# A change to a kernel

A Trainium2 kernel in Tile for eight cores. Each change is traced through the code before it is run; then its result is given, and at the end why.

## The inputs

From the reference program:

~~~python
kernel_name = 'mk_seq_postln_d1_jaxref_r4_b59cee'
_drawn_inputs = setup_float32
def setup_float32(seed: int=0):
    np.random.seed(seed)
    _w = jnp.asarray
    def _L0_attn_setup():
        import jax, jax.numpy as jnp
        import numpy as np
        IN_FEATURES = 512
        HEAD_NUM = 64
        D = IN_FEATURES // HEAD_NUM
        SCALE = float(np.sqrt(D))
        key = jax.random.key(0)
        ks = jax.random.split(key, 9)
        F = IN_FEATURES
        x = jax.random.normal(ks[0], (4, 256, F), dtype=jnp.float32)
        w = lambda k: jax.random.normal(k, (F, F), dtype=jnp.float32) * 0.02
        b = lambda k: jax.random.normal(k, (F,), dtype=jnp.float32) * 0.01
        return {'x': x, 'Wq': w(ks[1]), 'bq': b(ks[2]), 'Wk': w(ks[3]), 'bk': b(ks[4]), 'Wv': w(ks[5]), 'bv': b(ks[6]), 'Wo': w(ks[7]), 'bo': b(ks[8])}
    _L0_attn_in = _L0_attn_setup()
    def _L0_ffn_setup():
        import jax, jax.numpy as jnp
        import numpy as np
        TOPK = 6
        CAP = 256
        ROUTE_SCALE = 1.0
        key = jax.random.key(0)
        k = jax.random.split(key, 6)
        B, T, C = (2, 512, 512)
        E, H, HS = (64, 64, 128)
        std = 0.01
        return {'x': jax.random.normal(k[0], (B, T, C), jnp.float32), 'w_gate': jax.random.normal(k[1], (C, E), jnp.float32) * std, 'w_shared_up': jax.random.normal(k[2], (C, 2 * HS), jnp.float32) * std, 'w_shared_down': jax.random.normal(k[3], (HS, C), jnp.float32) * std, 'w_up': jax.random.normal(k[4], (E, C, 2 * H), jnp.float32) * std, 'w_down': jax.random.normal(k[5], (E, H, C), jnp.float32) * std}
    _L0_ffn_in = _L0_ffn_setup()
    _d = {'L0_attn_x': _L0_attn_in['x'], 'L0_attn_Wq': _L0_attn_in['Wq'], 'L0_attn_bq': _L0_attn_in['bq'], 'L0_attn_Wk': _L0_attn_in['Wk'], 'L0_attn_bk': _L0_attn_in['bk'], 'L0_attn_Wv': _L0_attn_in['Wv'], 'L0_attn_bv': _L0_attn_in['bv'], 'L0_attn_Wo': _L0_attn_in['Wo'], 'L0_attn_bo': _L0_attn_in['bo'], 'L0_ffn_w_gate': _L0_ffn_in['w_gate'], 'L0_ffn_w_shared_up': _L0_ffn_in['w_shared_up'], 'L0_ffn_w_shared_down': _L0_ffn_in['w_shared_down'], 'L0_ffn_w_up': _L0_ffn_in['w_up'], 'L0_ffn_w_down': _L0_ffn_in['w_down']}
    _x0 = _d['L0_attn_x']
    _d['L0_attn_x'] = jax.random.normal(jax.random.fold_in(jax.random.key(0), 1), (1, 2048, 512), dtype=_x0.dtype)
    del _x0
    return _d
def setup_float32(seed=0):
    import zlib
    import numpy as np
    out = dict(_drawn_inputs(seed))
    spreads = {}
    factors = {'L0_attn_Wq': 8.0,
     'L0_attn_bq': 8.0,
     'L0_attn_Wk': 8.0,
     'L0_attn_bk': 8.0,
     'L0_attn_Wv': 7.693,
     'L0_attn_bv': 8.0,
     'L0_attn_Wo': 6.288,
     'L0_attn_bo': 5.907,
     'L0_ffn_w_gate': 8.0,
     'L0_ffn_w_shared_up': 8.0,
     'L0_ffn_w_shared_down': 8.0,
     'L0_ffn_w_up': 8.0,
     'L0_ffn_w_down': 8.0}
    for name, (base, spread) in spreads.items():
        noise = np.random.default_rng([zlib.crc32(name.encode()), seed]).standard_normal(out[name].shape)
        drawn = base * np.exp(spread * noise) if base else spread * noise
        out[name] = jnp.asarray(drawn.astype(out[name].dtype))
    for name, factor in factors.items():
        out[name] = (out[name] * factor).astype(out[name].dtype)
    return out
def setup_inputs():
    return {k: jnp.asarray(v).astype(jnp.bfloat16) for k, v in setup_float32(0).items()}
~~~

## The kernel

This version passes the check below. Parts that the changes do not touch are left out, as marked.

~~~python
import heapq
import numpy as np
import concourse.bass as bass
import concourse.tile as tile
from concourse import mybir
D = mybir.dt
ACT = mybir.ActivationFunctionType
ALU = mybir.AluOpType
AX = mybir.AxisListType
GROUPS = [list(range(8))]
PSUM = bass.MemoryType.PSUM
def input_shard_spec():
    c8 = ("core_a", "core_b", "hbm")
    return {
        "L0_attn_Wq": (None, c8),
        "L0_attn_Wk": (None, c8),
        "L0_attn_Wv": (None, c8),
        "L0_attn_bq": (c8,),
        "L0_attn_bk": (c8,),
        "L0_attn_bv": (c8,),
    }
class Task:
    def __init__(self, eng, dur, fn, deps, prio, acq, rel, lat):
        self.eng, self.dur, self.fn, self.prio = eng, dur, fn, prio
        self.deps = [d for d in deps if d is not None]
        self.acq, self.rel, self.lat = acq, rel, lat
        self.end = None
class Plan:
    SAME = {"DVE": 0.13, "ACT": 0.13, "PE": 0.0}
    def __init__(self, res):
        self.tasks = []
        self.res = {k: [0.0] * v for k, v in res.items()}
    def add(self, eng, dur, fn, deps=(), prio=0, acq=None, rel=(), lat=0.0):
        t = Task(eng, dur, fn, deps, prio, acq, rel, lat)
        self.tasks.append(t)
        return t
    def order(self):
        pending = list(self.tasks)
        free = {}
        out = []
        while pending:
            cand = {}
            for t in pending:
                if any(d.end is None for d in t.deps):
                    continue
                r = max([d.end + d.lat + (self.SAME.get(t.eng, 0.0) if d.eng == t.eng else 0.2) for d in t.deps], default=0.0)
                if t.acq is not None:
                    pool = self.res[t.acq]
                    if not pool:
                        continue
                    r = max(r, min(pool))
                cand.setdefault(t.eng, []).append((max(r, 0.0 if t.eng[0] == "*" else free.get(t.eng, 0.0)), t))
            best = None
            for eng, lst in cand.items():
                s0 = min(s for s, _ in lst)
                s, t = min(((s, t) for s, t in lst if s <= s0 + (0.25 if t.prio < 25 else 1e-9)), key=lambda p: p[1].prio)
                if best is None or s < best[0]:
                    best = (s, t)
            assert best is not None, "no runnable step"
            s, t = best
            if t.acq is not None:
                self.res[t.acq].remove(min(self.res[t.acq]))
            t.start, t.end = s, s + t.dur
            free[t.eng] = t.end
            for r in t.rel:
                self.res[r].append(t.end + 0.15)
            pending.remove(t)
            out.append(t)
        return out
def kernel(tc, ins, outs):
    nc = tc.nc
    x = ins["L0_attn_x"][0]
    out = outs[0][0]
    SC = float(1.0 / np.sqrt(8.0))
    ET = mybir.EngineType
    sel_np = np.zeros((64, 128), np.float32)
    for r in range(8):
        sel_np[r * 8 : r * 8 + r, :] = 1.0
    sel_dram = nc.inline_tensor(sel_np, name="sel_table")
    slot_np = np.tile(np.arange(32, dtype=np.float32)[None, :] - 200.0, (128, 1))
    slot_dram = nc.inline_tensor(slot_np, name="slot_table")
    from contextlib import ExitStack
    with ExitStack() as es:
        cp = es.enter_context(tc.tile_pool(name="const", bufs=1))
        ptp = es.enter_context(tc.tile_pool(name="ptp", bufs=7))
        sm = es.enter_context(tc.tile_pool(name="small", bufs=2))
        wk = es.enter_context(tc.tile_pool(name="work", bufs=1))
        psA = es.enter_context(tc.tile_pool(name="psA", bufs=2, space=PSUM))
        psB = es.enter_context(tc.tile_pool(name="psB", bufs=3, space=PSUM))
        psC = es.enter_context(tc.tile_pool(name="psC", bufs=1, space=PSUM))
        es.enter_context(tc.manual_schedule(engines={ET.PE, ET.Activation, ET.DVE}))
        def bank(dt=D.float32, shape=(128, 512)):
            return psB.tile(list(shape), dt, tag="bank", name="bank")
        def big():
            return psA.tile([128, 1024], D.float32, tag="big", name="big")
        def accb():
            return psC.tile([128, 512], D.float32, tag="acc", name="acc")
        P = Plan({"bank": 3, "big": 2, "acc": 1, "pt": 7, "or": 4, "xg": 4})
        xsrc = x.rearrange("(t p) f -> p t f", p=128)
        xn = []
        for c in range(8):
            t = wk.tile([128, 2, 512], D.bfloat16, tag="xn", bufs=8, name=f"xn{c}")
# ... lines 103 to 105 left out
        wqk = cp.tile([128, 4, 128], D.bfloat16, name="wqk")
        wv = cp.tile([128, 4, 64], D.bfloat16, name="wv")
        nc.scalar.dma_start(out=wqk[:, :, 64:128], in_=ins["L0_attn_Wq"].rearrange("(p k) n -> p k n", k=4))
        nc.scalar.dma_start(out=wqk[:, :, 0:64], in_=ins["L0_attn_Wk"].rearrange("(p k) n -> p k n", k=4))
        bqk_b = cp.tile([128, 1], D.bfloat16, name="bqk_b")
# ... lines 111 to 113 left out
        bv_c = cp.tile([128, 64], D.bfloat16, name="bv_c")
        nc.scalar.dma_start(out=bv_c[:], in_=ins["L0_attn_bv"].rearrange("(o n) -> o n", o=1).to_broadcast([128, 64]))
        bo_c = cp.tile([128, 512], D.bfloat16, name="bo_c")
        nc.scalar.dma_start(out=bo_c[:], in_=ins["L0_attn_bo"].rearrange("(o n) -> o n", o=1).to_broadcast([128, 512]))
        identb = cp.tile([128, 128], D.bfloat16, name="identb")
        nc.gpsimd.memset(identb[:], 1.0)
# ... lines 120 to 123 left out
        wsrc = cp.tile([128, 512], D.bfloat16, name="wsrc")
        nc.vector.memset(wsrc[:], 0.0)
        Q2 = wk.tile([128, 2048], D.float16, tag="Q2", name="Q2")
        K2 = wk.tile([128, 2048], D.float16, tag="K2", name="K2")
        KB = wk.tile([128, 2, 512], D.float16, tag="KB", name="KB")
        vaug = wk.tile([128, 16, 65], D.float16, name="vaug")
        nc.vector.memset(vaug[:, :, 64:65], 1.0)
        identf = cp.tile([128, 128], D.float32, name="identf")
        nc.gpsimd.tensor_copy(identf[:], identb[:])
        onesb = cp.tile([128, 128], D.bfloat16, name="onesb")
        nc.gpsimd.memset(onesb[:], 1.0)
        ltri = cp.tile([128, 128], D.bfloat16, name="ltri")
# ... lines 136 to 140 left out
        eps = cp.tile([128, 1], D.float32, name="eps")
        nc.gpsimd.memset(eps[:], 1e-5)
        zz = cp.tile([128, 64], D.float32, name="zz")
        nc.gpsimd.memset(zz[:], 0.0)
        magic = cp.tile([128, 1], D.float32, name="magic")
        nc.gpsimd.memset(magic[:], 1.5)
        bqk = cp.tile([128, 1], D.float32, name="bqk")
        bqs = cp.tile([128, 1], D.float32, name="bqs")
        G = {}
        T = {}
        def step(key, eng, dur, fn, deps=(), **kw):
            T[key] = P.add(eng, dur, fn, [T[d] for d in deps], **kw)
            return T[key]
        def pec(cols):
            return cols * 0.00051
        for c in range(8):
            step(("x", c), f"*x{c}", 3.0 + 0.8 * c, lambda: None)
        def bias_fn():
            nc.vector.tensor_copy(bqk[:], bqk_b[:])
            nc.vector.tensor_scalar_mul(bqs[:], bqk[:], SC)
# ... lines 161 to 164 left out
        KLP, VMP, VMB = 26, 20, "bank"
        EVS = {(0,0),(0,1),(1,0),(1,1),(2,0),(2,1),(3,0),(3,1)}
        def EVD(c, half):
            return (c, half) in EVS
        def tr_fn(c, half):
            if half == 0:
                xT[c] = wk.tile([128, 4, 512], D.bfloat16, tag="xT", bufs=4, name=f"xT{c}")
            pt = psA.tile([128, 2048], D.bfloat16, tag="big", name="big")
            for j in range(2):
                for kt in range(4):
                    nc.tensor.transpose(
                        pt[:, (j * 4 + kt) * 128 : (j * 4 + kt) * 128 + 128],
                        xn[2 * c + half][:, j, :].rearrange("p (a k) -> p k a", k=4)[:, kt, :],
                        identb[:],
                    )
            G["tr", c, half] = pt
        def ev_fn(c, half):
            dst = xT[c][:, :, half * 256 : half * 256 + 256].rearrange("p k (j a) -> p j k a", j=2)
            src = G["tr", c, half][:, 0:1024].rearrange("p (j k a) -> p j k a", j=2, k=4)
            if EVD(c, half):
                nc.vector.tensor_copy(dst, src)
            else:
                nc.scalar.copy(dst, src)
        def qk_fn(c):
            pq = G["qk", c] = bank()
            for kt in range(4):
                nc.tensor.matmul(pq[:], lhsT=wqk[:, kt, :], rhs=xT[c][:, kt, :], start=(kt == 0), stop=(kt == 3))
        def v_fn(c):
            pv = G["v", c] = bank() if VMB == "bank" else big()
            for j in range(4):
                for kt in range(4):
                    nc.tensor.matmul(
                        pv[:, j * 64 : j * 64 + 64],
                        lhsT=xT[c][:, kt, j * 128 : j * 128 + 128],
                        rhs=wv[:, kt, :],
                        start=(j == 0 and kt == 0),
                        stop=(j == 3 and kt == 3),
                        skip_group_check=True,
                    )
        def cs(c):
            return slice(512 * c, 512 * c + 512)
        def kev_fn(c):
            nc.scalar.activation(K2[0:64, cs(c)], G["qk", c][0:64, :], ACT.Identity, bias=bqk[0:64, :])
        def kb_fn(c):
            nc.gpsimd.tensor_copy(KB[64:128, c // 2, :], K2[0:64, cs(c)])
        def klo_fn(c):
            nc.vector.scalar_tensor_tensor(
                out=K2[64:128, cs(c)], in0=G["qk", c][0:64, :], scalar=bqk[0:64, :], in1=K2[0:64, cs(c)],
                op0=ALU.add, op1=ALU.subtract,
            )
        def one_fn(c):
            nc.gpsimd.memset(K2[96:97, cs(c)], 1.0)
        def qev_fn(c):
            nc.scalar.activation(Q2[64:128, cs(c)], G["qk", c][64:128, :], ACT.Identity, scale=SC, bias=bqs[64:128, :])
        def qd_fn(c):
            if c == 0:
                nc.vector.tensor_scalar(
                    out=Q2[0:64, cs(c)], in0=G["qk", c][64:128, :], scalar1=SC, scalar2=bqs[64:128, :],
                    op0=ALU.mult, op1=ALU.add,
                )
            else:
                nc.gpsimd.tensor_copy(Q2[0:64, cs(c)], Q2[64:128, cs(c)])
        def vev_fn(c):
            nc.scalar.copy(
                vaug[:, 4 * c : 4 * c + 4, 0:64], G["v", c][:, 0:256].rearrange("p (j f) -> p j f", j=4)
            )
        for c in range(4):
            for half in range(2):
                deps = [("x", 2 * c + half)]
                step(("tr", c, half), "PE", pec(1024), lambda c=c, h=half: tr_fn(c, h), deps, prio=10 + c, acq="big")
                on_dve = EVD(c, half)
                step(
                    ("ev", c, half), "DVE" if on_dve else "ACT", 0.6 if on_dve else 0.9,
                    lambda c=c, h=half: ev_fn(c, h), [("tr", c, half)], prio=10 + c, rel=["big"],
                )
            ev = [("ev", c, 0), ("ev", c, 1)]
# ... lines 241 to 243 left out
            if c == 0:
                step(("qd", c), "DVE", 0.6, lambda c=c: qd_fn(c), [("qev", c)], prio=10 + c)
            else:
                step(("qd", c), "POOL", 0.55, lambda c=c: qd_fn(c), [("qev", c)], prio=20 + c)
            step(
                ("klo", c), "DVE", 0.6, lambda c=c: klo_fn(c), [("kev", c), ("qd", c)], prio=KLP + c, rel=["bank"]
            )
            step(("one", c), "POOL", 0.3, lambda c=c: one_fn(c), [("klo", c)], prio=24 + c)
            if c % 2 == 1:
                step(("kb", c), "POOL", 0.55, lambda c=c: kb_fn(c), [("kev", c)], prio=19 + c)
        for c in range(4):
            ev = [("ev", c, 0), ("ev", c, 1)]
            step(("vm", c), "PE", 0.6, lambda c=c: v_fn(c), ev + ["wl", ("qk", 3)], prio=VMP + c, acq=VMB)
            step(("vev", c), "ACT", 0.3, lambda c=c: vev_fn(c), [("vm", c)], prio=VMP + c, rel=[VMB])
        def lw_fn():
            wo_b = wk.tile([128, 4, 512], D.bfloat16, tag="xT", bufs=4, name="wo_b")
            nc.sync.dma_start(out=wo_b[:], in_=ins["L0_attn_Wo"].rearrange("(k p) n -> p k n", p=128))
            wg_b = cp.tile([128, 4, 64], D.bfloat16, name="wg_b")
            nc.sync.dma_start(out=wg_b[:], in_=ins["L0_ffn_w_gate"].rearrange("(p k) n -> p k n", k=4))
            sel = cp.tile([8, 128], D.float32, name="sel")
            nc.sync.dma_start(out=sel[:], in_=sel_dram[bass.ds(pid * 8, 8), :])
            slotf = cp.tile([128, 32], D.float32, name="slotf")
            nc.sync.dma_start(out=slotf[:], in_=slot_dram[:, :])
            slotb = cp.tile([128, 32], D.bfloat16, name="slotb")
            nc.gpsimd.tensor_copy(slotb[:], slotf[:])
            G.update(slotb=slotb)
            xo = [cp.tile([128, 512], D.bfloat16, name=f"xo{h}") for h in range(2)]
            for h in range(2):
                nc.sync.dma_start(out=xo[h][:], in_=x[bass.ds(pid * 128 + h * 1024, 128), :])
            wsu = cp.tile([128, 4, 256], D.bfloat16, name="wsu")
            nc.sync.dma_start(out=wsu[:], in_=ins["L0_ffn_w_shared_up"].rearrange("(p k) n -> p k n", k=4))
            wsd = cp.tile([128, 512], D.bfloat16, name="wsd")
            nc.sync.dma_start(out=wsd[:], in_=ins["L0_ffn_w_shared_down"][:, :])
            wu, wd = [], []
            for g in range(8):
                t = cp.tile([128, 8, 4, 128], D.bfloat16, name=f"wu{g}")
# ... lines 280 to 283 left out
            for g in range(4):
                t = cp.tile([128, 8, 512], D.bfloat16, name=f"wd{g}")
# ... lines 286 to 290 left out
            wo = [wk.tile([128, 2, 512], D.float32r, tag="wo", bufs=2, name=f"wo{i}") for i in range(2)]
            for i in range(2):
                nc.gpsimd.tensor_copy(wo[i][:], wo_b[:, 2 * i : 2 * i + 2, :])
            wg = cp.tile([128, 4, 64], D.float32, name="wg")
            nc.gpsimd.tensor_copy(wg[:], wg_b[:])
            selb = cp.tile([8, 128], D.bfloat16, name="selb")
            nc.gpsimd.tensor_copy(selb[:], sel[:])
            xob = [cp.tile([128, 512], D.float32, name=f"xob{h}") for h in range(2)]
# ... lines 299 to 302 left out
        feats = [wk.tile([128, 8, 64], D.float32, tag="or", bufs=4, name=f"feats{h}") for h in range(2)]
        fr = [wk.tile([128, 8, 64], D.float32, tag="or", bufs=4, name=f"fr{h}") for h in range(2)]
        mx = cp.tile([128, 16, 2], D.float32, name="mx")
        P1E = 0
        CH = [(0, 2), (2, 3), (5, 3), (8, 3), (11, 3), (14, 2)]
        def p1_mm(j, u):
            ps = G["p1", j, u] = big()
            nc.tensor.matmul(
                ps[:, 0:512], lhsT=Q2[0:64, j * 128 : j * 128 + 128], rhs=K2[0:64, 1024 * u : 1024 * u + 512],
                start=True, stop=True,
            )
            nc.tensor.matmul(
                ps[:, 512:1024], lhsT=Q2[64:128, j * 128 : j * 128 + 128], rhs=KB[64:128, u, :],
                start=True, stop=True,
            )
        def p1_red(j, u):
            nc.vector.tensor_reduce(out=mx[:, j, u : u + 1], in_=G["p1", j, u][:], axis=AX.X, op=ALU.max)
# ... lines 320 to 326 left out
        def mr_red(c):
            j0, n = CH[c]
            G["m4", c] = sm.tile([128, 4], D.bfloat16, tag="m4", name="m4")
            nc.vector.tensor_reduce(out=G["m4", c][:, 0:n], in_=mx[:, j0 : j0 + n, :], axis=AX.X, op=ALU.max)
        def mr_tr(c):
            pm = G["pm", c] = bank(D.bfloat16, (128, 1024))
            for j in range(CH[c][1]):
                nc.tensor.transpose(pm[0:1, j * 128 : j * 128 + 128], G["m4", c][:, j : j + 1], identb[:])
        def mr_ev(c):
            j0, n = CH[c]
            nc.scalar.mul(Q2[96:97, j0 * 128 : (j0 + n) * 128], G["pm", c][0:1, 0 : n * 128], -1.0)
        def s_fn(c, tt):
            j0, n = CH[c]
            ps = G["s", c, tt] = bank()
            nc.tensor.matmul(
                ps[:, 0 : n * 128], lhsT=K2[:, tt * 128 : tt * 128 + 128],
                rhs=Q2[:, j0 * 128 : (j0 + n) * 128], start=True, stop=True,
            )
        def e_fn(c, tt):
            n = CH[c][1]
            pt = G["pt", c, tt] = ptp.tile([128, 384], D.float16, tag="pt", name="pt")
            nc.scalar.activation(pt[:, 0 : n * 128], G["s", c, tt][:, 0 : n * 128], ACT.Exp)
# ... lines 349 to 361 left out
        def n_fn(c):
            j0, n = CH[c]
            accv = G["acc", c][:, 0 : n * 65].rearrange("p (j f) -> p j f", j=n)
            rc = sm.tile([128, 4, 1], D.float32, tag="rc", name="rc")
            nc.vector.reciprocal(rc[:, 0:n], accv[:, :, 64:65])
            nc.vector.tensor_tensor(
                out=feats[c // 3][:, j0 % 8 : j0 % 8 + n, :],
                in0=accv[:, :, 0:64],
                in1=rc[:, 0:n].to_broadcast([128, n, 64]),
                op=ALU.mult,
            )
        def nb_fn(c):
            j0, n = CH[c]
            f = feats[c // 3][:, j0 % 8 : j0 % 8 + n, :]
            nc.gpsimd.tensor_tensor(out=f, in0=f, in1=bv_c[:].unsqueeze(1).to_broadcast([128, n, 64]), op=ALU.add)
# ... lines 377 to 400 left out
        def a2a_fn(h):
            with tc.collective(replica_groups=GROUPS, shared_outs=[fr[h][:]], sems=1) as cc:
                (r,) = cc.sems
                inc = cc.remote_dma_broadcast_einops(fr[h][:], feats[h][:], remote_sem=r, rearrange="R p S f -> S p R f")
                cc.wait_inc(r, inc, acquire=[fr[h][:]])
        for h in range(2):
            step(("a2a", h), "*cc", 3.0 + (2.0 if h == 0 else 0.5), lambda h=h: a2a_fn(h), [("nb", 3 * h + i) for i in range(3)])
        x1 = [cp.tile([128, 512], D.float32, name=f"x1_{h}") for h in range(2)]
        x1T = [cp.tile([128, 4, 128], D.bfloat16, name=f"x1T{h}") for h in range(2)]
        def pbank(h):
            return big() if h == 0 else bank()
        def pa_tr(h):
            pf = G["pf", h] = pbank(h)
            fv = fr[h][:].rearrange("p r f -> p (r f)")
            for kt in range(4):
                nc.tensor.transpose(pf[:, kt * 128 : kt * 128 + 128], fv[:, kt * 128 : kt * 128 + 128], identf[:])
        def pa_ev(h):
            G["fT", h] = sm.tile([128, 4, 128], D.float32r, tag="fx", bufs=1, name="fT")
            nc.scalar.copy(G["fT", h][:], G["pf", h][:, 0:512].rearrange("p (k a) -> p k a", k=4))
        def pa_wo(h):
            pw = G["pw", h] = pbank(h)
            for kt in range(4):
                nc.tensor.matmul(pw[:, 0:512], lhsT=G["fT", h][:, kt, :], rhs=G["wo"][kt // 2][:, kt % 2, :], start=(kt == 0), stop=(kt == 3))
        def pa_add(h):
            G["y", h] = sm.tile([128, 512], D.float32, tag="y", bufs=1, name="y")
            nc.vector.tensor_tensor(out=G["y", h][:], in0=G["pw", h][:, 0:512], in1=G["xo"][h][:], op=ALU.add)
        def ln_stats(key, src):
            st = sm.tile([128, 6], D.float32, tag="lnst", name="st")
            nc.vector.bn_stats(out=st[:], in_=src())
            G["mv", key] = sm.tile([128, 2], D.float32, tag="lnmv", name="mv")
            nc.vector.bn_aggr(out=G["mv", key][:], in_=st[:])
        def ln_newton(key):
            rs = G["rs", key] = sm.tile([128, 1], D.float32, tag="lnrs", name="rs")
            ve = G["ve", key] = sm.tile([128, 1], D.float32, tag="lnve", name="ve")
            nc.vector.tensor_scalar_add(ve[:], G["mv", key][:, 1:2], 1e-5)
            ri = rs[:].bitcast(D.int32)
            nc.vector.tensor_scalar(out=ri, in0=ve[:].bitcast(D.int32), scalar1=1, scalar2=None, op0=ALU.logical_shift_right)
            nc.vector.tensor_scalar(out=ri, in0=ri, scalar1=-1.0, scalar2=float(0x5F3759DF), op0=ALU.mult, op1=ALU.add)
        def ln_newton2(key):
            rs, ve = G["rs", key], G["ve", key]
            w = sm.tile([128, 1], D.float32, tag="lnw", name="w")
            for _ in range(3):
                nc.gpsimd.tensor_tensor(out=w[:], in0=rs[:], in1=rs[:], op=ALU.mult)
                nc.gpsimd.tensor_tensor(out=w[:], in0=w[:], in1=ve[:], op=ALU.mult)
                nc.gpsimd.tensor_scalar(out=w[:], in0=w[:], scalar1=-0.5, scalar2=1.5, op0=ALU.mult, op1=ALU.add)
                nc.gpsimd.tensor_tensor(out=rs[:], in0=rs[:], in1=w[:], op=ALU.mult)
        def ln_sqrt(key):
            G["sd", key] = sm.tile([128, 1], D.float32, tag="lnsd", name="sd")
            nc.scalar.activation(G["sd", key][:], G["mv", key][:, 1:2], ACT.Sqrt, bias=eps[:])
        def ln_recip(key):
            G["rs", key] = sm.tile([128, 1], D.float32, tag="lnrs", name="rs")
            nc.vector.reciprocal(G["rs", key][:], G["sd", key][:])
        def ln_norm(key, dst, src):
            nc.vector.tensor_scalar(
                out=dst, in0=src, scalar1=G["mv", key][:, 0:1], scalar2=G["rs", key][:],
                op0=ALU.subtract, op1=ALU.mult,
            )
        def pb_tr(h):
            px = G["px", h] = pbank(h)
            for kt in range(4):
                nc.tensor.transpose(
                    px[:, kt * 128 : kt * 128 + 128],
                    x1[h][:].rearrange("p (a k) -> p k a", k=4)[:, kt, :],
                    identf[:],
                )
        def pb_ev1(h):
            nc.scalar.copy(x1T[h][:], G["px", h][:, 0:512].rearrange("p (k a) -> p k a", k=4))
        def pb_ev2(h):
            G["xf", h] = sm.tile([128, 4, 128], D.float32, tag="fx", bufs=1, name="xf")
            nc.vector.tensor_copy(G["xf", h][:], G["px", h][:, 0:512].rearrange("p (k a) -> p k a", k=4))
        def pg_mm(h):
            pg = G["pg", h] = pbank(h)
            for kt in range(4):
                nc.tensor.matmul(
                    pg[:, 0:64], lhsT=G["xf", h][:, kt, :], rhs=G["wg"][:, kt, :], start=(kt == 0), stop=(kt == 3)
                )
        msk = [cp.tile([128, 64], D.bfloat16, name=f"msk{h}") for h in range(2)]
        wgt = [cp.tile([128, 64], D.float32, name=f"wgt{h}") for h in range(2)]
        cnt = [cp.tile([1, 64], D.bfloat16, name=f"cnt{h}") for h in range(2)]
        cntr = [cp.tile([8, 64], D.bfloat16, name=f"cntr{h}") for h in range(2)]
        def g_tanh(h):
            G["gs", h] = sm.tile([128, 64], D.float32, tag="gs", name="gs")
            nc.scalar.activation(G["gs", h][:], G["pg", h][:, 0:64], ACT.Tanh, scale=0.5)
        def g_top(h):
            s = G["gs", h]
            nc.vector.tensor_scalar(out=s[:], in0=s[:], scalar1=0.5, scalar2=0.5, op0=ALU.mult, op1=ALU.add)
            t8 = sm.tile([128, 8], D.float32, tag="t8", name="t8")
            nc.vector.max(out=t8[:], in_=s[:])
            gt = sm.tile([128, 64], D.float32, tag="ggt", name="ggt")
            ngt = sm.tile([128, 1], D.float32, tag="gngt", name="gngt")
            nc.vector.tensor_scalar(out=gt[:], in0=s[:], scalar1=t8[:, 5:6], scalar2=None, op0=ALU.is_gt)
            eq = sm.tile([128, 64], D.float32, tag="geq", name="geq")
            nc.vector.tensor_scalar(out=eq[:], in0=s[:], scalar1=t8[:, 5:6], scalar2=None, op0=ALU.is_equal)
            nc.vector.tensor_reduce(out=ngt[:], in_=gt[:], axis=AX.X, op=ALU.add)
            pre = sm.tile([128, 64], D.float32, tag="gpre", name="gpre")
# ... lines 496 to 503 left out
        def g_wgt(h):
            s = G["gs", h]
            ws = sm.tile([128, 1], D.float32, tag="gws", name="gws")
            nc.vector.tensor_tensor(out=s[:], in0=s[:], in1=msk[h][:], op=ALU.mult)
            nc.vector.tensor_reduce(out=ws[:], in_=s[:], axis=AX.X, op=ALU.add)
            nc.vector.reciprocal(ws[:], ws[:])
            nc.vector.tensor_scalar_mul(wgt[h][:], s[:], ws[:])
        def c_mm(h):
            G["pc", h] = pbank(h)
            nc.tensor.matmul(G["pc", h][0:1, 0:64], lhsT=onesb[:, 0:1], rhs=msk[h][:], start=True, stop=True)
        def c_ev(h):
            nc.scalar.copy(cnt[h][:], G["pc", h][0:1, 0:64])
        def c_ag(h):
            with tc.collective(replica_groups=GROUPS, shared_outs=[cntr[h][:]], sems=1) as cc:
                (r,) = cc.sems
                inc = cc.remote_dma_broadcast_einops(cntr[h][:], cnt[h][:], remote_sem=r, repeat="R p e -> S (R p) e")
                cc.wait_inc(r, inc, acquire=[cntr[h][:]])
        def g2_mm(h):
            pp = G["pp", h] = pbank(h)
            nc.tensor.matmul(pp[:, 0:64], lhsT=ltri[:], rhs=msk[h][:], start=True, stop=False)
            if h == 1:
                nc.tensor.matmul(pp[:, 0:64], lhsT=onesb[0:8, :], rhs=cntr[0][:], start=False, stop=False)
            nc.tensor.matmul(pp[:, 0:64], lhsT=G["selb"][:], rhs=cntr[h][:], start=False, stop=True)
        def grouped(t):
            return t[:].rearrange("p (Q b i) -> p Q i b", Q=8, b=2)
        def natural(t):
            return t.rearrange("p (Q i b) -> p Q i b", Q=8, b=2)
        wf = [cp.tile([128, 64], D.float32, name=f"wf{h}") for h in range(2)]
        wfg = [cp.tile([128, 64], D.bfloat16, name=f"wfg{h}") for h in range(2)]
        def g2_wf(h):
            nc.vector.scalar_tensor_tensor(
                out=wf[h][:], in0=G["pp", h][:, 0:64], scalar=256.0, in1=wgt[h][:], op0=ALU.is_lt, op1=ALU.mult
            )
            nc.vector.tensor_copy(grouped(wfg[h]), natural(wf[h][:]))
        loc = [cp.tile([128, 64], D.float32, name=f"loc{h}") for h in range(2)]
        locg = [cp.tile([128, 64], D.bfloat16, name=f"locg{h}") for h in range(2)]
        flag = [cp.tile([1, 1], D.int32, name=f"flag{h}") for h in range(2)]
        def gl_mm(h):
            G["pl", h] = pbank(h)
            nc.tensor.matmul(G["pl", h][:, 0:64], lhsT=ltri[:], rhs=msk[h][:], start=True, stop=True)
        def gl_m(h):
            nc.vector.scalar_tensor_tensor(
                out=loc[h][:], in0=G["pl", h][:, 0:64], scalar=-200.0, in1=msk[h][:], op0=ALU.add, op1=ALU.mult
            )
            nc.vector.tensor_copy(grouped(locg[h]), natural(loc[h][:]))
        def flag_fn(h):
            fm = sm.tile([1, 1], D.float32, tag="fm", name="fm")
            nc.vector.tensor_reduce(out=fm[:], in_=cnt[h][:], axis=AX.X, op=ALU.max)
            nc.vector.tensor_copy(flag[h][:], fm[:])
        for h in range(2):
            p0 = 20 if h == 0 else 22
            PB = "big" if h == 0 else "bank"
            step(("pa_tr", h), "PE", 0.84, lambda h=h: pa_tr(h), [("a2a", h)] + [("p1r", 12, 1)] * (h == 0), prio=p0, acq=PB)
            step(("pa_ev", h), "ACT", 0.48, lambda h=h: pa_ev(h), [("pa_tr", h)], prio=p0, rel=[PB])
            step(("pa_wo", h), "PE", pec(2048), lambda h=h: pa_wo(h), [("pa_ev", h), "lw"], prio=p0, acq=PB)
            step(("pa_add", h), "DVE", 0.6, lambda h=h: pa_add(h), [("pa_wo", h)], prio=p0, rel=[PB])
            step(("l1s", h), "DVE", 0.75, lambda h=h: ln_stats(("a", h), lambda: G["y", h][:]), [("pa_add", h)], prio=p0)
            if h == 0:
                step(("l1q", h), "DVE", 0.5, lambda h=h: ln_newton(("a", h)), [("l1s", h)], prio=p0)
                step(("l1r", h), "POOL", 2.0, lambda h=h: ln_newton2(("a", h)), [("l1q", h)], prio=p0)
            else:
                step(("l1q", h), "ACT", 2.8, lambda h=h: ln_sqrt(("a", h)), [("l1s", h)], prio=p0)
                step(("l1r", h), "DVE", 0.2, lambda h=h: ln_recip(("a", h)), [("l1q", h)], prio=p0)
            step(("l1n", h), "DVE", 0.6, lambda h=h: ln_norm(("a", h), x1[h][:], G["y", h][:]), [("l1r", h)], prio=p0)
            step(("pb_tr", h), "PE", 0.84, lambda h=h: pb_tr(h), [("l1n", h)], prio=p0, acq=PB)
            step(("pb_e1", h), "ACT", 0.48, lambda h=h: pb_ev1(h), [("pb_tr", h)], prio=p0)
            step(("pb_e2", h), "DVE", 0.6, lambda h=h: pb_ev2(h), [("pb_e1", h)], prio=p0, rel=[PB])
            step(("pg", h), "PE", 0.5, lambda h=h: pg_mm(h), [("pb_e2", h), "lw"], prio=p0, acq=PB)
            step(("gtanh", h), "ACT", 0.15, lambda h=h: g_tanh(h), [("pg", h)], prio=p0, rel=[PB])
            step(("gtop", h), "DVE", 1.8, lambda h=h: g_top(h), [("gtanh", h)], prio=p0)
            step(("gwgt", h), "DVE", 0.8, lambda h=h: g_wgt(h), [("gtop", h)], prio=p0)
            step(("cmm", h), "PE", 0.05, lambda h=h: c_mm(h), [("gtop", h)], prio=p0, acq=PB)
            step(("cev", h), "ACT", 0.1, lambda h=h: c_ev(h), [("cmm", h)], prio=p0, rel=[PB])
            step(("cag", h), "*cc", 3.0, lambda h=h: c_ag(h), [("cev", h)])
            step(
                ("g2mm", h), "PE", 0.15, lambda h=h: g2_mm(h), [("cag", h), ("cag", 0)], prio=p0, acq=PB
            )
            step(("g2wf", h), "DVE", 0.2, lambda h=h: g2_wf(h), [("g2mm", h), ("gwgt", h)], prio=p0, rel=[PB])
            step(("glmm", h), "PE", 0.05, lambda h=h: gl_mm(h), [("gtop", h)], prio=p0, acq=PB)
            step(("glm", h), "DVE", 0.4, lambda h=h: gl_m(h), [("glmm", h)], prio=p0, rel=[PB])
            step(("flag", h), "DVE", 0.35, lambda h=h: flag_fn(h), [("cev", h)], prio=p0)
        Hs = [cp.tile([128, 128], D.bfloat16, name=f"Hs{h}") for h in range(2)]
        x1b = [cp.tile([128, 512], D.bfloat16, name=f"x1b{h}") for h in range(2)]
        hT = [cp.tile([128, 8, 128], D.bfloat16, name=f"hT{h}") for h in range(2)]
        oh, ohw, xg, oT = {}, {}, {}, {}
        def x1b_fn(h):
            nc.gpsimd.tensor_copy(x1b[h][:], x1[h][:])
        def oh_fn(h, q):
            if q % 2 == 0:
                oh[h, q // 2] = wk.tile([128, 32, 32], D.bfloat16, tag="xn", bufs=8, name=f"oh{h}{q}")
            nc.vector.tensor_tensor(
                out=oh[h, q // 2][:, 16 * (q % 2) : 16 * (q % 2) + 16, :],
                in0=locg[h][:, 16 * q : 16 * q + 16].unsqueeze(2).to_broadcast([128, 16, 32]),
                in1=G["slotb"][:].unsqueeze(1).to_broadcast([128, 16, 32]), op=ALU.is_equal,
            )
        def ohw_fn(h, k):
            ohw[h, k] = wk.tile([128, 32, 32], D.bfloat16, tag="xn", bufs=8, name=f"ohw{h}{k}")
            nc.gpsimd.tensor_tensor(
                out=ohw[h, k][:], in0=oh[h, k][:],
                in1=wfg[h][:, 32 * k : 32 * k + 32].unsqueeze(2).to_broadcast([128, 32, 32]), op=ALU.mult,
            )
        def ga_fn(h, q, k2):
            if k2 == 0:
                xg[h, q] = wk.tile([128, 4, 512], D.bfloat16, tag="xT", bufs=4, name=f"xg{h}{q}")
            ps = G["ga", h, q, k2] = big()
            for i in range(2):
                nc.tensor.matmul(
                    ps[:, 512 * i : 512 * i + 512],
                    lhsT=x1b[h][:].rearrange("p (a k) -> p k a", k=4)[:, 2 * k2 + i, :],
                    rhs=oh[h, q // 2][:, 16 * (q % 2) : 16 * (q % 2) + 16, :].rearrange("p e s -> p (e s)"),
                    start=True, stop=True,
                )
        def ge_fn(h, q, k2):
            dst = xg[h, q][:, 2 * k2 : 2 * k2 + 2, :].rearrange("p k s -> p (k s)")
            (nc.scalar.copy if k2 == 0 else nc.vector.tensor_copy)(dst, G["ga", h, q, k2][:])
        def um_fn(h, q):
            ps = G["u", h, q] = bank()
            for g in range(4):
                Q, b = 2 * q + g // 2, g % 2
                for kt in range(4):
                    for i in range(4):
                        e = 8 * Q + 2 * i + b
                        o = (4 * g + i) * 32
                        nc.tensor.matmul(
                            ps[32 * i : 32 * i + 32, 128 * g : 128 * g + 128], lhsT=xg[h, q][:, kt, o : o + 32],
                            rhs=G["wu"][e // 8][:, e % 8, kt, :],
                            start=(g == 0 and kt == 0), stop=(g == 3 and kt == 3), skip_group_check=True,
                        )
        def ua_fn(h, q):
            sg = G["sg", h, q] = sm.tile([128, 4, 64], D.bfloat16, tag="sg", bufs=3, name="sg")
            nc.scalar.activation(sg[:], G["u", h, q][:].rearrange("p (g n) -> p g n", g=4)[:, :, 0:64], ACT.Silu)
        def ux_fn(h, q):
            hq = G["hq", h, q] = sm.tile([128, 4, 64], D.bfloat16, tag="hq", bufs=2, name="hq")
            nc.vector.tensor_tensor(
                out=hq[:], in0=G["u", h, q][:].rearrange("p (g n) -> p g n", g=4)[:, :, 64:128], in1=G["sg", h, q][:],
                op=ALU.mult,
            )
        def ht_fn(h, q):
            pt = G["ht", h, q] = bank(D.bfloat16, (128, 1024))
            for k in range(2):
                nc.tensor.transpose(
                    pt[:, 128 * k : 128 * k + 128],
                    G["hq", h, q][:, 2 * k : 2 * k + 2, :].rearrange("p g n -> p (g n)"), identb[:],
                )
        def he_fn(h, q):
            nc.vector.tensor_copy(
                hT[h][:, 2 * q : 2 * q + 2, :].rearrange("p k s -> p (k s)"), G["ht", h, q][:, 0:256]
            )
        def dm_fn(h, Q):
            ps = G["d", h, Q] = big()
            for b in range(2):
                for i in range(4):
                    nc.tensor.matmul(
                        ps[32 * i : 32 * i + 32, 512 * b : 512 * b + 512],
                        lhsT=hT[h][64 * b : 64 * b + 64, Q, 32 * i : 32 * i + 32],
                        rhs=G["wd"][Q // 2][64 * b : 64 * b + 64, 4 * (Q % 2) + i, :],
                        start=True, stop=True, skip_group_check=True,
                    )
        def de_fn(h, Q):
            o = G["or", h, Q] = wk.tile([128, 1024], D.bfloat16, tag="or", bufs=4, name="orr")
            (nc.scalar.copy if DEA(Q) else nc.vector.tensor_copy)(o[:], G["d", h, Q][:])
        def DEA(Q):
            return Q % 4 != 3
        def ot_fn(h, k):
            pt = G["ot", h, k] = bank(D.bfloat16, (128, 1024))
            w = ohw[h, k][:].rearrange("p e s -> p (e s)")
            for g in range(8):
                nc.tensor.transpose(pt[:, 128 * g : 128 * g + 128], w[:, 128 * g : 128 * g + 128], identb[:])
        def oe_fn(h, k):
            if k == 0:
                oT[h] = wk.tile([128, 16, 128], D.bfloat16, tag=("Q2", "K2")[h], name=f"oT{h}")
            nc.vector.tensor_copy(
                oT[h][:, 8 * k : 8 * k + 8, :].rearrange("p g t -> p (g t)"), G["ot", h, k][:]
            )
        def cm_fn(h, Q):
            if Q == 0:
                G["po", h] = accb()
                nc.tensor.matmul(G["po", h][:], lhsT=Hs[h][:], rhs=G["wsd"][:], start=True, stop=False)
            for b in range(2):
                nc.tensor.matmul(
                    G["po", h][:], lhsT=oT[h][:, 2 * Q + b, :], rhs=G["or", h, Q][:, 512 * b : 512 * b + 512],
                    start=False, stop=(Q == 7 and b == 1),
                )
        def us_mm(h):
            ps = G["us", h] = bank()
            for which in range(2):
                for kt in range(4):
                    nc.tensor.matmul(
                        ps[:, which * 128 : which * 128 + 128], lhsT=G["wsu"][:, kt, which * 128 : which * 128 + 128],
                        rhs=x1T[h][:, kt, :],
                        start=(which == 0 and kt == 0), stop=(which == 1 and kt == 3), skip_group_check=True,
                    )
        def us_act(h):
            sg = G["sgs", h] = sm.tile([128, 4, 64], D.bfloat16, tag="sg", bufs=3, name="sg")
            nc.scalar.activation(sg[:, 0:2, :].rearrange("p a b -> p (a b)"), G["us", h][:, 128:256], ACT.Silu)
        def us_mul(h):
            nc.vector.tensor_tensor(
                out=Hs[h][:], in0=G["us", h][:, 0:128], in1=G["sgs", h][:, 0:2, :].rearrange("p a b -> p (a b)"),
                op=ALU.mult,
            )
        ovw = cp.tile([128, 64], D.float32, name="ovw")
        ovs = cp.tile([128, 128], D.bfloat16, name="ovs")
        ovh = cp.tile([128, 128], D.bfloat16, name="ovh")
        def over_fn(h):
            rv = nc.values_load(
                flag[h][:], engines={ET.PE, ET.Activation, ET.DVE}, min_val=0, max_val=128,
                skip_runtime_bounds_check_because="a count of 128 tokens' selections of one expert",
            )
            with tc.If(rv > 32):
                nc.vector.scalar_tensor_tensor(
                    out=ovw[:], in0=loc[h][:], scalar=-168.0, in1=wf[h][:], op0=ALU.is_ge, op1=ALU.mult
                )
                nc.vector.tensor_tensor(out=ovw[:], in0=ovw[:], in1=msk[h][:], op=ALU.mult)
                ps = accb()
                for e in range(64):
                    b = e % 2
                    for kt in range(4):
                        nc.tensor.matmul(
                            ps[:, 0:128], lhsT=G["wu"][e // 8][:, e % 8, kt, :], rhs=x1T[h][:, kt, :],
                            start=(kt == 0), stop=(kt == 3),
                        )
                    nc.scalar.activation(ovs[64:128, :], ps[0:64, 0:128], ACT.Silu)
                    nc.vector.tensor_tensor(
                        out=ovh[64 * b : 64 * b + 64, :], in0=ps[64:128, 0:128], in1=ovs[64:128, :], op=ALU.mult
                    )
                    nc.tensor.matmul(
                        ps[:], lhsT=ovh[64 * b : 64 * b + 64, :],
                        rhs=G["wd"][e // 16][64 * b : 64 * b + 64, (e % 16) // 2, :], start=True, stop=True,
                    )
                    nc.vector.scalar_tensor_tensor(
                        out=x1[h][:], in0=ps[:], scalar=ovw[:, e : e + 1], in1=x1[h][:], op0=ALU.mult, op1=ALU.add
                    )
        def l2_add(h):
            G["y2", h] = sm.tile([128, 512], D.float32, tag="y", bufs=1, name="y")
            nc.vector.tensor_tensor(out=G["y2", h][:], in0=G["po", h][:], in1=x1[h][:], op=ALU.add)
        def l2_norm(h, q):
            og = G["og", h, q] = cp.tile([128, 256], D.bfloat16, name=f"og{h}{q}")
            ln_norm(("b", h), og[:], G["y2", h][:, 256 * q : 256 * q + 256])
        def fin(h, q):
            tag = "wo" if h == 0 else ("Q2", "K2")[q]
            o = wk.tile([128, 8, 256], D.bfloat16, tag=tag, bufs=2 if h == 0 else 1, name=f"oall{h}{q}")
            with tc.collective(replica_groups=GROUPS, shared_outs=[o[:]], sems=1) as cc:
                (r,) = cc.sems
                inc = cc.remote_dma_broadcast_einops(o[:], G["og", h, q][:], remote_sem=r, repeat="R p f -> S p R f")
                cc.wait_inc(r, inc, acquire=[o[:]])
            dst = out[h * 1024 : (h + 1) * 1024, 256 * q : 256 * q + 256].rearrange("(r p) f -> p r f", p=128)
            for i in range(2):
                nc.sync.dma_start(out=dst[:, 4 * i : 4 * i + 4], in_=o[:, 4 * i : 4 * i + 4])
        last_e = ("e", 5, 15)
        for h in range(2):
            p0 = 200 + 100 * h
            step(("x1b", h), "POOL", 0.65, lambda h=h: x1b_fn(h), [("l1n", h)], prio=20)
            step(("usm", h), "PE", pec(1024), lambda h=h: us_mm(h), [("pb_e1", h), ("e", 5, 10)], prio=p0 + 40, acq="bank")
            step(("usa", h), "ACT", 0.2, lambda h=h: us_act(h), [("usm", h), last_e], prio=p0 + 40)
            step(("usx", h), "DVE", 0.2, lambda h=h: us_mul(h), [("usa", h)], prio=p0 + 40, rel=["bank"])
            for q in range(4):
                step(("oh", h, q), "DVE", 0.6, lambda h=h, q=q: oh_fn(h, q), [("glm", h), "lw", ("tr", 3, 1)], prio=p0)
                for k2 in range(2):
                    step(
                        ("ga", h, q, k2), "PE", pec(1024), lambda h=h, q=q, k2=k2: ga_fn(h, q, k2),
                        [("oh", h, q), ("x1b", h), "lw"],
                        prio=p0 + 1 + q, acq="big",
                    )
                    step(
                        ("ge", h, q, k2), "ACT" if k2 == 0 else "DVE", 0.92 if k2 == 0 else 1.13,
                        lambda h=h, q=q, k2=k2: ge_fn(h, q, k2), [("ga", h, q, k2)] + ([("um", 0, q)] if h else []),
                        prio=p0 + 1 + q, rel=["big"],
                    )
                step(
                    ("um", h, q), "PE", 1.15, lambda h=h, q=q: um_fn(h, q), [("ge", h, q, 0), ("ge", h, q, 1)],
                    prio=p0 + 1 + q, acq="bank",
                )
                step(("ua", h, q), "ACT", 0.28, lambda h=h, q=q: ua_fn(h, q), [("um", h, q), last_e], prio=p0 + 1 + q)
                step(("ux", h, q), "DVE", 0.35, lambda h=h, q=q: ux_fn(h, q), [("ua", h, q)], prio=p0 + 1 + q, rel=["bank"])
                step(("ht", h, q), "PE", 0.14, lambda h=h, q=q: ht_fn(h, q), [("ux", h, q)], prio=p0 + 1 + q, acq="bank")
                step(("he", h, q), "DVE", 0.22, lambda h=h, q=q: he_fn(h, q), [("ht", h, q)], prio=p0 + 1 + q, rel=["bank"])
            for k in range(2):
                step(
                    ("ohw", h, k), "POOL", 1.1, lambda h=h, k=k: ohw_fn(h, k),
                    [("g2wf", h), ("oh", h, 2 * k), ("oh", h, 2 * k + 1)], prio=p0,
                )
                step(
                    ("ot", h, k), "PE", 0.55, lambda h=h, k=k: ot_fn(h, k), [("ohw", h, k)], prio=p0 + 20, acq="bank"
                )
                step(
                    ("oe", h, k), "DVE", 0.62, lambda h=h, k=k: oe_fn(h, k), [("ot", h, k), ("s", 5, 15)],
                    prio=p0 + 20, rel=["bank"],
                )
            step(
                ("over", h), "*ov", 0.0, lambda h=h: over_fn(h),
                [("flag", h), ("g2wf", h), last_e] + ([("l2a", 0)] if h else []), lat=0.5,
            )
            for Q in range(8):
                step(("dm", h, Q), "PE", 0.35, lambda h=h, Q=Q: dm_fn(h, Q), [("he", h, Q // 2)], prio=p0 + 10 + Q, acq="big")
                step(
                    ("de", h, Q), "ACT" if DEA(Q) else "DVE", 0.92 if DEA(Q) else 1.13, lambda h=h, Q=Q: de_fn(h, Q),
                    [("dm", h, Q)], prio=p0 + 10 + Q, acq="or", rel=["big"],
                )
                step(
                    ("cm", h, Q), "PE", pec(1024) + (0.27 if Q == 0 else 0.0), lambda h=h, Q=Q: cm_fn(h, Q),
                    [("de", h, Q), ("oe", h, Q // 4)] + ([("cm", h, Q - 1)] if Q else [("usx", h), ("over", h)]),
                    prio=p0 + 30 + Q, acq="acc" if Q == 0 else None, rel=["or"],
                )
            step(("l2a", h), "DVE", 0.6, lambda h=h: l2_add(h), [("cm", h, 7)], prio=7, rel=["acc"])
            step(("l2s", h), "DVE", 0.75, lambda h=h: ln_stats(("b", h), lambda: G["y2", h][:]), [("l2a", h)], prio=7)
            step(("l2q", h), "ACT", 2.8, lambda h=h: ln_sqrt(("b", h)), [("l2s", h)], prio=7)
            step(("l2r", h), "DVE", 0.2, lambda h=h: ln_recip(("b", h)), [("l2q", h)], prio=7)
            for q in range(2):
                step(("l2n", h, q), "DVE", 0.35, lambda h=h, q=q: l2_norm(h, q), [("l2r", h)], prio=7)
                step(("fin", h, q), "*cc", 7.0, lambda h=h, q=q: fin(h, q), [("l2n", h, q), ("s", 5, 15)])
        wps = accb()
        for _ in range(8):
            nc.tensor.matmul(wps[:], lhsT=wsrc[:, 0:128], rhs=wsrc[:], start=True, stop=True)
        seq = P.order()
        pe_end = 0.0
        for t in seq:
            if t.eng == "PE":
                gap = t.start - pe_end
                if pe_end > 0.0 and t.start < T["av", 0, 0].start and gap > 0.35:
                    for _ in range(int((gap - 0.08) / 0.27)):
                        nc.tensor.matmul(wps[:], lhsT=wsrc[:, 0:128], rhs=wsrc[:], start=True, stop=True)
                pe_end = t.end
            t.fn()
~~~

## The check

Each version is built for the chip and then run in the instruction-level simulator with its race detector on. The run must end, and the outputs must be finite and agree with the reference within bounds. A version can fail by a data race, a semaphore race, a deadlock, NaN or inf, wrong values, a read of memory that it has not written, or a refusal by the build. The simulator fills memory that was never written with NaN and refuses most reads of bytes that still belong to an earlier tile. Tile gives a tile its slot at its first write; tiles of one tag take their slots in the order in which the code first writes them, while other ready work may be reordered; a deadlock over slots is found when the kernel is built.

## Change 1, to the kernel above

~~~diff
--- before.py
+++ after.py
@@ -7,6 +7,7 @@
 ACT = mybir.ActivationFunctionType
 ALU = mybir.AluOpType
 AX = mybir.AxisListType
+SLOTS = 16
 GROUPS = [list(range(8))]
 PSUM = bass.MemoryType.PSUM
 def input_shard_spec():
@@ -78,6 +79,7 @@
         sel_np[r * 8 : r * 8 + r, :] = 1.0
     sel_dram = nc.inline_tensor(sel_np, name="sel_table")
     slot_np = np.tile(np.arange(32, dtype=np.float32)[None, :] - 200.0, (128, 1))
+    slot_np[:, SLOTS:] = 999.0
     slot_dram = nc.inline_tensor(slot_np, name="slot_table")
     from contextlib import ExitStack
     with ExitStack() as es:
@@ -702,37 +704,47 @@
                 op=ALU.mult,
             )
         ovw = cp.tile([128, 64], D.float32, name="ovw")
-        ovs = cp.tile([128, 128], D.bfloat16, name="ovs")
-        ovh = cp.tile([128, 128], D.bfloat16, name="ovh")
         def over_fn(h):
             rv = nc.values_load(
                 flag[h][:], engines={ET.PE, ET.Activation, ET.DVE}, min_val=0, max_val=128,
                 skip_runtime_bounds_check_because="a count of 128 tokens' selections of one expert",
             )
-            with tc.If(rv > 32):
+            with tc.If(rv > SLOTS):
                 nc.vector.scalar_tensor_tensor(
-                    out=ovw[:], in0=loc[h][:], scalar=-168.0, in1=wf[h][:], op0=ALU.is_ge, op1=ALU.mult
+                    out=ovw[:], in0=loc[h][:], scalar=SLOTS - 200.0, in1=wf[h][:], op0=ALU.is_ge, op1=ALU.mult
                 )
                 nc.vector.tensor_tensor(out=ovw[:], in0=ovw[:], in1=msk[h][:], op=ALU.mult)
-                ps = accb()
-                for e in range(64):
-                    b = e % 2
+                ps = big()
+                acc = accb()
+                for g in range(16):
                     for kt in range(4):
                         nc.tensor.matmul(
-                            ps[:, 0:128], lhsT=G["wu"][e // 8][:, e % 8, kt, :], rhs=x1T[h][:, kt, :],
+                            ps[:, 0:512].rearrange("p (e n) -> p e n", e=4), lhsT=x1T[h][:, kt, :],
+                            rhs=G["wu"][g // 2][:, 4 * (g % 2) : 4 * (g % 2) + 4, kt, :],
                             start=(kt == 0), stop=(kt == 3),
                         )
-                    nc.scalar.activation(ovs[64:128, :], ps[0:64, 0:128], ACT.Silu)
+                    u = ps[:, 0:512].rearrange("p (e n) -> p e n", e=4)
+                    sg = sm.tile([128, 4, 64], D.bfloat16, tag="sg", bufs=3, name="sg")
+                    nc.scalar.activation(sg[:], u[:, :, 0:64], ACT.Silu)
+                    ov = sm.tile([128, 4, 64], D.float32, tag="ov", bufs=1, name="ov")
+                    nc.vector.tensor_tensor(out=ov[:], in0=u[:, :, 64:128], in1=sg[:], op=ALU.mult)
                     nc.vector.tensor_tensor(
-                        out=ovh[64 * b : 64 * b + 64, :], in0=ps[64:128, 0:128], in1=ovs[64:128, :], op=ALU.mult
+                        out=ov[:], in0=ov[:], in1=ovw[:, 4 * g : 4 * g + 4].unsqueeze(2).to_broadcast([128, 4, 64]),
+                        op=ALU.mult,
                     )
-                    nc.tensor.matmul(
-                        ps[:], lhsT=ovh[64 * b : 64 * b + 64, :],
-                        rhs=G["wd"][e // 16][64 * b : 64 * b + 64, (e % 16) // 2, :], start=True, stop=True,
-                    )
-                    nc.vector.scalar_tensor_tensor(
-                        out=x1[h][:], in0=ps[:], scalar=ovw[:, e : e + 1], in1=x1[h][:], op0=ALU.mult, op1=ALU.add
-                    )
+                    for k in range(2):
+                        nc.tensor.transpose(
+                            ps[:, 512 + 128 * k : 640 + 128 * k], ov[:, 2 * k : 2 * k + 2, :].rearrange("p e n -> p (e n)"),
+                            identf[:],
+                        )
+                    oh2 = sm.tile([128, 2, 128], D.bfloat16, tag="ov2", bufs=1, name="ov2")
+                    nc.vector.tensor_copy(oh2[:].rearrange("p k t -> p (k t)"), ps[:, 512:768])
+                    for k in range(2):
+                        nc.tensor.matmul(
+                            acc[:], lhsT=oh2[:, k, :], rhs=G["wd"][g // 4][:, 2 * (g % 4) + k, :],
+                            start=(g == 0 and k == 0), stop=(g == 15 and k == 1),
+                        )
+                nc.vector.tensor_tensor(out=x1[h][:], in0=acc[:], in1=x1[h][:], op=ALU.add)
         def l2_add(h):
             G["y2", h] = sm.tile([128, 512], D.float32, tag="y", bufs=1, name="y")
             nc.vector.tensor_tensor(out=G["y2", h][:], in0=G["po", h][:], in1=x1[h][:], op=ALU.add)
@@ -791,7 +803,8 @@
                 )
             step(
                 ("over", h), "*ov", 0.0, lambda h=h: over_fn(h),
-                [("flag", h), ("g2wf", h), last_e] + ([("l2a", 0)] if h else []), lat=0.5,
+                [("flag", h), ("g2wf", h), ("x1b", h), last_e, ("l2a", 0) if h else ("n", 5)], lat=0.5,
+                acq="big", rel=["big"],
             )
             for Q in range(8):
                 step(("dm", h, Q), "PE", 0.35, lambda h=h, Q=Q: dm_fn(h, Q), [("he", h, Q // 2)], prio=p0 + 10 + Q, acq="big")
~~~

### Trace

1. The hunks in order.
 - `SLOTS = 16` is a new constant.
 - `slot_np[:, SLOTS:] = 999.0` alters table columns 16 to 31, and so slotf and slotb.
 - `over_fn` drops ovs and ovh, and the branch becomes `rv > SLOTS` with threshold `SLOTS - 200.0`. It takes a `big()` tile (2 PSUM banks) and the `accb()` bank, loops over 16 groups of 4 experts, and uses tags "sg" (3 slots), "ov" (1) and "ov2" (1). x1[h] is updated once at the end.
 - The `over` step gains deps ("x1b", h) and, for h=0, ("n", 5), and gets `acq="big", rel=["big"]`.

2. Table. `np.tile` yields a writable array, so the assignment holds. Live values are -200 to -185, all exact in bf16; 999 rounds to 1000. Can 1000 match locg? `gl_m` gives (position - 200)*msk, which is at most -72 when selected and 0 otherwise, so there is no match. Positions of 16 and up find no slot, and their columns of xg are zero, giving silu(0)*0 = 0. Closed.

3. Is every dropped selection picked up exactly once? Slots hold loc -200 to -185; ovw takes `loc >= -184`, the next integer. Unselected entries (loc 0) also pass the comparison, but the next line multiplies by msk. A core with maximum count 16 has positions 0 to 15 only, so `rv > 16` is exact. The average load is 128*6/64 = 12, so a maximum above 16 is to be expected: the branch is now probably really taken, and its body has to be right.

4. Up-projection. For g=0 the rhs is `wu[0][:, 0:4, kt, :]`; g=7 gives wu[3], experts 4 to 7; g=15 gives wu[7], 4 to 7. That agrees with `G["wu"][e // 8][:, e % 8, kt, :]` for e = 4g..4g+3. lhsT is x1T (128 features by 128 tokens), with the same "(a k)" split as `pb_tr`. The output is tokens by 4x128 fp32, 2048 bytes, exactly bank 0 of ps. kt=0 starts, kt=3 stops. Gate columns 0:64 go to Silu and 64:128 to the product, as in `um_fn` with `ua_fn` and `ux_fn`. Closed.

5. Elementwise operands. The first `tensor_tensor` reads u (PSUM) and sg (SBUF): one PSUM input, which is legal where the Trainium skill's PSUM page allows VectorE at most one. The second is SBUF only; ovw columns 4g..4g+3 broadcast over 64, in natural expert order like loc and wf. All start at partition 0.

6. Transposes and down-projection. Two fp32 transposes of [128,128] with identf write ps columns 512:640 and 640:768, inside bank 1. Row 64*b+n of half k is expert 4g+2k+b. The rhs is `wd[g // 4][:, 2*(g%4)+k, :]`. The old index for e=4g+2k+b is wd[e//16], (e%16)//2 = 2*(g%4)+k, partitions 64b. For g=0,k=0: experts 0,1, index 0. For g=7,k=1: experts 30,31, wd[1] index 7. For g=15,k=1: experts 62,63, wd[3] index 7. All agree.

7. Does a start flag wipe the open sum? acc starts once, at g=0,k=0, and stops at g=15,k=1. The other PE writes in that span go to the two banks of ps. The PSUM page limits a first-matmul clear to the bank written, so acc survives. Bank 0 holds no open sum across groups.

8. Loop ordering. g=1 matmuls overwrite bank 0 after ACT and DVE have read it; ov (one slot) is rewritten after the g=0 transposes; ov2 after the down matmuls. PE order is up, transpose, down; DVE order is product, weight, copy. Each wait points to an earlier item, and Tile's tracking of the tiles supplies it. No cycle.

9. x1 hazard. `x1b_fn` on POOL reads x1; with ("x1b", h) as a dependency it is issued before the update, so Tile sees read then write. `pb_tr` precedes through g2wf. `l2_add` follows through cm. Closed.

10. acc slot. For h=0, ("n", 5) places over after the last attention reader; for h=1, ("l2a", 0) after po's reader. `cm(h,0)`, the next accb, depends on over. The warm-up matmuls on wps are emitted only before ("av",0,0). Closed.

11. big slot. The plan gives over a slot only when a releaser has been issued, so one of two is free. Could the plan stall? Six dm steps ahead of over would fill 4 "or" slots and both bigs, while cm waits for over. At h=0, dm needs ua, hence last_e, then ux, ht, he; a sixth dm needs he(0,2) and several 0.92 copies. over needs n5 and g2wf(0), whose chain starts after chunk 2. At h=1, oh(1) waits for glm(1), and ga, ge, um, ua, ux, ht, he come before dm, several microseconds; g2wf(1) lies about 4 after gtop, and l2a(0) should be earlier. Six dm steps first looks unlikely on these durations; part of the plan's input is left out, so this is a remaining risk.

12. sg slots. Three unread sg tiles whose ux or usx is issued after over would block the loop on DVE. ux follows ua by about 0.2 with a similar priority, so one or two live tiles are plausible and three unlikely; a free slot keeps the loop going.

13. Space, per partition in bytes, from printed tiles padded to 32: const 133536 without ovs/ovh, work 61472, ptp 5376, small 9472, total 209856; ov 1024 and ov2 512 give 211392. The SBUF page's usable space is about 208 KiB, leaving about 1,400. Net growth is 1024. Parts of lw_fn and g_top are left out; a few small tiles would fit.

14. Weighing. Arithmetic, indices, flags and ordering close. The riskiest new access is the acc bank inside the branch, closed by `("l2a", 0) if h else ("n", 5)`; the remaining risk is a stall over big or sg, and after it space. The forecast is a pass.

Verdict before the run: it passes the check (chance of passing: 77 in 100).

### Result

The version deadlocked.

~~~text
concourse.bass_interp.DeadlockException: Deadlock detected!
Tile sg_2383 (needed by I-2374, BassTileConditionalBlock from kernel.py::712) is waiting for a slot of tag 'sg' (without tag= or offset=, a tile's tag is its name) of pool 'small' (bufs=3); only 2 of that tag's slots are held (by sg_2165, sg_2367), but this control-flow block can't start until as many are free as its body uses.
If the tiles on a line above must be live at the same time, raise bufs= for their tag or give some of them another tag.
Core 0, ins I-2621, InstMatmult from kernel.py::629 deadlocked waiting for instruction I-2374, BassTileConditionalBlock from kernel.py::712 to start in instruction I-2621
Core 0, ins I-2622, InstMatmult from kernel.py::629 deadlocked waiting for instruction I-2621, InstMatmult from kernel.py::629 to start in instruction I-2622
Core 0, ins I-2623, InstMatmult from kernel.py::629 deadlocked waiting for instruction I-2621, InstMatmult from kernel.py::629 to start in instruction I-2623
Core 0, ins I-2625, InstMatmult from kernel.py::629 deadlocked waiting for instruction I-2621, InstMatmult from /op
~~~

## Trying a fix

The message says that sg_2383, needed by the block at line 712 (`with tc.If(rv > SLOTS)`), lacks an "sg" slot: sg_2165 and sg_2367 hold two of three, and the block starts only when as many are free as its body uses. The change put `sg = sm.tile(..., tag="sg", bufs=3` into a loop of 16 groups, so the body can use all three. `ua_fn` and `us_act` also take "sg"; their tiles are freed by `ux_fn` and `us_mul` on DVE. The plan has no resource for "sg", so `over` may stand between writer and reader: the reader waits behind the block, the block for its slot. Line 629, the matmul in `um_fn`, is queued PE work behind it. Step 12's one free slot was not enough. A repair can take the body's tile off "sg". Tag "ov2" is used only inside the body, and its slot already has the 512 bytes needed. The message is cut at its end.

~~~diff
--- before.py
+++ after.py
@@ -725,5 +725,5 @@
                         )
                     u = ps[:, 0:512].rearrange("p (e n) -> p e n", e=4)
-                    sg = sm.tile([128, 4, 64], D.bfloat16, tag="sg", bufs=3, name="sg")
+                    sg = sm.tile([128, 4, 64], D.bfloat16, tag="ov2", bufs=1, name="ovsg")
                     nc.scalar.activation(sg[:], u[:, :, 0:64], ACT.Silu)
                     ov = sm.tile([128, 4, 64], D.float32, tag="ov", bufs=1, name="ov")
~~~

Of the tags "ov", "ov2", "big" and "acc" the block then needs one slot each; the first two have no user outside it, and the plan provides the others. Inside, ovsg is read by the product before oh2 is written, and the next ovsg waits for down matmuls queued before the next up matmuls, so no cycle appears. No space is added. The risk is a second fault in the branch that this deadlock hid; a pass is likely. Chance of passing: 82 in 100.

The patched version passed the check.

The run confirms that taking the body's tile off "sg" lets the block start, and that no further fault shows in the check; the patched version was not run on a chip. It cures the fault. It gives up no overlap: PE's queue already puts the next up matmuls behind the down matmuls, and DVE's the copy into `oh2` behind the product. A constant tile made outside the block, as `ovs` was, would be another place to mend.

## Why change 1 failed

The rule comes from the message: a control-flow block starts only when the slots its whole body takes for tiles first written in it are free; by the Tile page, the instructions in it cannot be interleaved with those outside. What protected these lines before was that the old body took no tile from `sm`: `ovs` and `ovh` were constant tiles made outside the block.

On a chip. The build stops while the instructions are being ordered, so no program exists and nothing reaches a chip.

The trace in hindsight. Step 12 reached the right tag and closed it wrongly: "a free slot keeps the loop going". It treated the `If` body as ordinary instructions that claim slots one by one. Three live tiles outside were not needed: the message shows that two held slots stopped the block, and if the body counts for all 3 slots, one would.

The printed code showed the exposure. The resources in `P = Plan({"bank": 3, ...})` include no "sg", and `over` names no `ux` or `usx` among its dependencies; at h=1 only those of h=0 precede it, through `("l2a", 0)`. `usa` and `ua` wait for `last_e`, as `over` does, so at h=0 they can become ready around the same time and their readers can follow it. The message is cut before it names the readers of the two held tiles, so their place behind the block is inferred from this order.

Step 8 looked only at waits inside the loop. Step 3's question whether the branch is taken does not matter for this fault: the build stops regardless. Steps 4 to 7 agree with the code, and the pass of the patched version is consistent with them. Step 13's total was not rechecked beyond the build's acceptance; the patch adds no tag and enlarges no slot.

To carry over. When the body of a `tc.If` starts drawing tiles from a tag that code outside also uses, count the slots the whole body needs and check that enough outside tiles have their last reader issued before the block to leave that many free. A tag used only in the body avoids the question.
